# A change to a kernel

A Trainium2 kernel in raw Bass. Each change is traced through the code before it is run; then its result is given, and at the end why.

## The inputs

From the reference program:

~~~python
kernel_name = 'mk_metaformer_d1_conv_nchw256_r4_01f3b1'
~~~

The reference program's inputs, by name, type and shape:

~~~text
x: float32 [8, 64, 32, 32]
L0_conv_Wqkv: float32 [192, 64]
L0_conv_bqkv: float32 [192]
L0_conv_Wout: float32 [64, 64]
L0_conv_bout: float32 [64]
L0_ffn_Wr: float32 [64, 8]
L0_ffn_br: float32 [8]
L0_ffn_W1: float32 [8, 64, 128]
L0_ffn_b1: float32 [8, 128]
L0_ffn_W2: float32 [8, 128, 64]
L0_ffn_b2: float32 [8, 64]
L0_ffn_gamma: float32 [64]
L0_ffn_beta: float32 [64]
~~~

## The kernel

This version passes the check below. Parts that the changes do not touch are left out, as marked.

~~~python
from contextlib import ExitStack
import concourse.bass as bass
from concourse import mybir
from concourse.alu_op_type import AluOpType as ALU
F32 = mybir.dt.float32
F16 = mybir.dt.float16
BF16 = mybir.dt.bfloat16
U32 = mybir.dt.uint32
ACT = mybir.ActivationFunctionType
AX_X = mybir.AxisListType.X
P = 128
B, C, N = 8, 64, 1024
NP = B // 2
CH = N // P
G2 = 2 * CH
HALF = N // 2
HEADS = 8
D = C // HEADS
E, F = 8, 128
TOP = 2
# ... lines 21 to 29 left out
def offsets(cols):
    at, out = 0, {}
# ... lines 32 to 38 left out
def build_program(nc, x_tok, x_cha, small, w12, consts, constb, out):
    with ExitStack() as ctx:
        def sb(name, shape, dt=F32):
            return ctx.enter_context(nc.sbuf_tensor(name, shape, dt))
        def sem(name):
            return ctx.enter_context(nc.semaphore(name))
# ... lines 45 to 50 left out
        T = sb("T", [P, NP, N])
# ... lines 52 to 55 left out
        HI = sb("HI", [P, NP, N], F16)
        LO = sb("LO", [P, NP, N], F16)
        ST = sb("ST", [P, B, N], F16)
        H = sb("H", [P, 2, 2, N])
# ... lines 60 to 64 left out
        w1hl = sb("w1hl", [P, E, 2, F], F16)
        w2c = sb("w2c", [P, E * C])
        b2c = sb("b2c", [P, E])
        bst = sb("bst", [P, NP, CH, 6])
        v1 = sb("v1", [P, NP * G2])
        rt1 = sb("rt1", [P, NP, G2])
# ... lines 71 to 81 left out
        cbs = sb("cbs", [P, B])
        RW = sb("RW", [P, 2, HALF])
        bst2 = sb("bst2", [P, NP, CH, 6])
        v2 = sb("v2", [P, NP * G2])
        nwt = sb("nwt", [P, 3, NP * G2])
        r2 = sb("r2", [P, NP, G2])
        v3 = sb("v3", [P, NP, G2])
        r3 = sb("r3", [P, NP, G2])
        rd = sb("rd", [P, 2, G2])
# ... lines 91 to 97 stand in the diff
        rx = sb("rx", [P, 2, (E + 1) * B])
        rsm = sb("rsm", [P, 8, B])
        m8 = sb("m8", [P, B, 8])
        i8 = sb("i8", [P, B, 8], U32)
        wk = sb("wk", [P, B, TOP])
        w1g = sb("w1g", [P, 2, TOP, 2, 2, F], F16)
        w2g = sb("w2g", [P, 2, 2, TOP, C])
        iota = sb("iota", [P, E])
        i8f = sb("i8f", [P, TOP, B])
        hot = sb("hot", [P, TOP, B * E])
        hb = sb("hb", [P, 3, B * E])
        b1s = sb("b1s", [P, TOP, B])
        wz = sb("wz", [P, HALF], BF16)
# ... lines 111 to 115 left out
        def cf(name, p0=0, p1=P):
            a, b = OFF_C[name]
            return cst[p0:p1, a:b]
# ... lines 119 to 124 left out
            return ap.rearrange("p (q h b) -> p h q b", h=2, b=2)
        WQ, WK = slice(0, C), slice(C, 2 * C)
        pA = ctx.enter_context(nc.psum_tensor("pA", [P, N], F32))
        pB = ctx.enter_context(nc.psum_tensor("pB", [P, N], F32))
        pC = ctx.enter_context(nc.psum_tensor("pC", [P, N], F32))
# ... lines 130 to 136 stand in the diff
        def pair_view(ap):
            return ap.rearrange("p (l c) -> p l c", l=2)
        ps_g = [q[:, 0:2 * G1] for q in small_bank]
        ps_p1 = [pair_view(q[:, 260:388]) for q in small_bank]
        ps_vb = [pair_view(q[:, 0:128]) for q in small_bank]
        ps_s = [pair_view(q[:, 128:256]) for q in small_bank]
        ps_aw = pB[:, 0:HALF]
# ... lines 144 to 153 stand in the diff
        s_x = [sem(f"s_x{p}") for p in range(NP)]
        s_ut = [sem(f"s_ut{p}") for p in range(NP)]
        s_fin = [sem(f"s_fin{i}") for i in range(2 * NP)]
# ... lines 157 to 164 stand in the diff
        def split3(engine, link, b, n, src, done):
            to = slice(b, b + n)
            link(engine.tensor_copy(R3[:, to, 0, :], src))
            engine.tensor_tensor(rd[:, to, :], src, R3[:, to, 0, :], ALU.subtract)
            link(engine.tensor_tensor(R3[:, to, 1, :], src, R3[:, to, 0, :], ALU.subtract))
            engine.tensor_tensor(R3[:, to, 2, :], rd[:, to, :], R3[:, to, 1, :], ALU.subtract).then_inc(done, 1)
        def add_residual(engine, queue, p, h):
            queue.wait_ge(s["vv"], 2 * p + h + 1)
            queue.wait_ge(s["tbeta"], p + 1)
            cols = slice(h * HALF, (h + 1) * HALF)
            engine.tensor_tensor(OUT[:, p, cols], V[:, p, cols], T[:, p, cols], ALU.add).then_inc(s_fin[2 * p + h], 1)
        @block.sync
        def _(sp):
# ... lines 178 to 186 left out
            for p in range(NP):
                for half, src, done in ((0, HI, s["hi"]), (1, LO, s["lo"])):
                    sp.wait_ge(done, 2 * p + 2)
                    for h in range(2):
                        sp.dma_start(ST[half * C:(half + 1) * C, 2 * p:2 * p + 2, h * HALF:(h + 1) * HALF],
                                     src[h * C:(h + 1) * C, p, :].rearrange("c (b n) -> c b n", b=2)
                                     ).then_inc(s_st[p], 16)
# ... lines 194 to 202 left out
        def _(act):
            for p in range(2):
                act.dma_start(XT[:, p, HALF:N], x_tok[:, p, HALF:N]).then_inc(s_xh[p][1], 16)
# ... lines 206 to 208 left out
            for p in range(NP):
                for b in range(2):
                    act.dma_start(X[C:P, p, b * HALF:(b + 1) * HALF],
                                  x_cha[b * C:(b + 1) * C, p, HALF:N]).then_inc(s_x[p], 16)
            def evac_gram(g):
                act.wait_ge(s["gram"], g + 1)
                nc.scalar.copy(Gs[:, g, :], ps_g[g]).then_inc(s["gs"], 1)
            def evac_u(p):
                act.wait_ge(s["tb"], p + 1)
                nc.scalar.copy(U[:, p, :], ut[:, :]).then_inc(s["u"], 1)
# ... lines 219 to 224 left out
            def evac_b1(g):
                act.wait_ge(s["b1"], g + 1)
                nc.scalar.copy(B1s[:, g, :, :], ps_b1[g]).then_inc(s["b1s"], 1)
            def evac_mt(g):
                act.wait_ge(s["mt"], g + 1)
                nc.scalar.copy(MTs[:, 2 * g:2 * g + 2, :], ps_mt[g]).then_inc(s["mts"], 1)
            def split_w1(h):
                act.wait_ge(s["w1p"], h + 1)
                src = ps_w1[h].rearrange("p (e f) -> p e f", f=F)
# ... lines 234 to 239 stand in the diff
                nc.scalar.copy(HI[:, p, cols], UF[:, p, cols]).then_inc(s["hi"], 1)
            def add_beta(p):
                nc.scalar.activation(T[:, p, :], T[:, p, :], ACT.Identity, bias=w("beta")).then_inc(s["tbeta"], 1)
            act.wait_ge(s["wcp"], 1)
            nc.scalar.mul(wTc[:, WQ], ps_aw[:, 0:C], D ** -0.5)
            nc.scalar.copy(wTc[:, C:3 * C], ps_aw[:, C:3 * C])
            nc.scalar.mul(bqs[:, :], w("bq"), D ** -0.5)
            nc.scalar.copy(b2c[:, :], ps_aw[:, 260:260 + E])
            act.wait_ge(s["wrz"], 1)
            for h in range(2):
                nc.scalar.copy(wrbd[h * C:(h + 1) * C, h * E:(h + 1) * E],
                               ps_aw[h * C:(h + 1) * C, 3 * C:3 * C + E]).then_inc(s["wrd"], 1)
            nc.scalar.copy(wvc[:, :], ps_aw[:, 300:300 + C]).then_inc(s["wcv"], 1)
            act.wait_ge(s["bvz"], 1)
            act.wait_ge(s_wsm, 16)
            for b in range(2):
                nc.scalar.copy(bvbd[b * C:(b + 1) * C, b:b + 1], w("bv", b * C, (b + 1) * C)).then_inc(s["bvd"], 1)
# ... lines 257 to 262 left out
            evac_gram(1)
            evac_u(3)
            evac_b1(0)
            evac_mt(0)
            softmax_exp(1)
# ... lines 268 to 273 stand in the diff
            round_hi(0, 1)
# ... lines 275 to 285 stand in the diff
            def half_tanh():
# ... lines 287 to 295 stand in the diff
                act.wait_ge(s["b1d"], k + 1)
                return b1s[:, k, 2 * p + b:2 * p + b + 1]
            def gelu(p, k, b):
                step = TOP * p + k
                bias = gelu_bias(p, k, b)
                act.wait_ge(s["mm1"], 2 * step + b + 1)
                if step >= 2:
                    act.wait_ge(s["mm2"], step - 1)
                nc.scalar.activation(H[:, step % 2, b, :], h_ps[b][:, :], ACT.Gelu, bias=bias,
                                     scale=1.0 / (S_U * S_W)).then_inc(s["gelu"], 1)
            def square_z(p):
                act.wait_ge(s["mm2"], TOP * (p + 1))
# ... lines 308 to 310 left out
                for n, b in enumerate((1, 0)):
                    if n:
                        act.wait_ge(s["zs"], 2 * p + 1)
                    cols = slice(b * HALF, (b + 1) * HALF)
                    nc.scalar.activation(SQ[:, p % 2, cols], y_ps[:, cols], ACT.Square,
                                         bias=c2[:, 2 * p + b:2 * p + b + 1]).then_inc(s["sq3"], 1)
            def evac_rows3(p):
# ... lines 318 to 320 left out
                nc.scalar.copy(RW[:, p % 2, 0:HALF // 2], pM[:, 0:HALF // 2]).then_inc(s["rw3"], 1)
            for step in range(TOP * NP):
                p, k = step // TOP, step % TOP
                if k == 1 and p >= 1:
                    square_z(p - 1)
                gelu(p, k, 0)
# ... lines 327 to 345 left out
        def _(pool):
# ... lines 347 to 351 left out
            nc.gpsimd.memset(wz[:, :], 1.0).then_inc(s["wz"], 1)
            nc.gpsimd.memset(UT[:, :, :, 0:P + 2:P + 1], 1.0).then_inc(s["ones"], 1)
            nc.gpsimd.memset(bvbd[:, :], 0.0).then_inc(s["bvz"], 1)
            def low(p, b):
                pool.wait_ge(s["hi"], 2 * p + b + 1)
                cols = slice(b * HALF, (b + 1) * HALF)
                nc.gpsimd.tensor_tensor(LO[:, p, cols], UF[:, p, cols], HI[:, p, cols],
                                        ALU.subtract).then_inc(s["lo"], 1)
            def low_w1(h):
                pool.wait_ge(s["w1f"], h + 1)
                e = slice(h * E // 2, (h + 1) * E // 2)
                nc.gpsimd.tensor_tensor(w1hl[:, e, 1, :],
                                        w1f[:, h * HALF:(h + 1) * HALF].rearrange("p (e f) -> p e f", f=F),
                                        w1hl[:, e, 0, :], ALU.subtract).then_inc(s["w1l"], 1)
            def load_expert(p, k, b):
                return nc.gpsimd.value_load(i8[0:1, 2 * p + b, k:k + 1], min_val=0, max_val=E - 1)
            def gather_w1(p, k, b, expert):
                if p >= 2:
                    pool.wait_ge(s["mm1"], 2 * TOP * (p - 1))
                nc.gpsimd.tensor_copy(w1g[:, p % 2, k, b, :, :], w1hl[:, bass.ds(expert, 1), :, :]).then_inc(s["w1g"], 1)
            def load_experts(p):
                pool.wait_ge(s["top"], 2)
                experts = [[load_expert(p, k, b) for b in range(2)] for k in range(TOP)]
                for k in range(TOP):
                    for b in range(2):
                        gather_w1(p, k, b, experts[k][b])
                return experts
            def gather_w2(p, experts):
                if p >= 2:
                    pool.wait_ge(s["mm2"], TOP * (p - 1))
                for k in range(TOP):
                    for b in range(2):
                        nc.gpsimd.tensor_tensor(w2g[:, p % 2, b, k, :], w2c[:, bass.ds(experts[k][b] * C, C)],
                                                wk[:, 2 * p + b, k:k + 1].broadcast_to([P, C]),
                                                ALU.mult).then_inc(s["g2"], 1)
            nc.gpsimd.memset(wrbd[:, :], 0.0).then_inc(s["wrz"], 1)
            nc.gpsimd.memset(brz[:, :], 0.0).then_inc(s["brzz"], 1)
            nc.gpsimd.memset(ones_m[:, :], 1.0 / (S_U * N)).then_inc(s["onesm"], 1)
# ... lines 390 to 393 left out
            nc.gpsimd.tensor_copy(brz[:, :].rearrange("p (b k e) -> p b k e", b=4, e=E)[:, :, 0, :],
                                  w("br").unsqueeze(1).broadcast_to([P, 4, E])).then_inc(s["brz"], 1)
            low_w1(0)
            low_w1(1)
            low(0, 0)
            low(0, 1)
            pool.wait_ge(s["top"], 1)
            pool.wait_ge(s["w1h"], 2)
# ... lines 402 to 411 stand in the diff
            low(1, 1)
            gather_w2(1, load_experts(1))
            for p in range(2, NP):
                low(p, 0)
# ... lines 416 to 431 left out
        def _(dve):
            count = [0]
            def link(ins, between=None):
                count[0] += 1
                ins.then_inc(s["dve"], 1)
                if between:
                    between()
                dve.wait_ge(s["dve"], count[0])
            def rsqrt(v, m, out, done, between=None, at=0):
                y, t, q = (nwt[:, i, at:at + m] for i in range(3))
                link(nc.vector.tensor_scalar(y.bitcast(U32), v.bitcast(U32), -0.5, float(0x5F3759DF), ALU.mult,
                                             ALU.add), between)
                link(nc.vector.tensor_tensor(t, y, y, ALU.mult), between)
# ... lines 445 to 451 left out
                nc.vector.scalar_tensor_tensor(out=out, in0=t, scalar=RS_A3, in1=y, op0=ALU.add,
                                               op1=ALU.mult).then_inc(done, 1)
            def token_stats(p, j):
                if p < 2 and j % (CH // 2) == 0:
                    dve.wait_ge(s_xh[p][j // (CH // 2)], 16)
# ... lines 457 to 461 left out
            def rstd1(p, n, between=None):
                cols = slice(p * G2, (p + n) * G2)
# ... lines 464 to 466 left out
            def scale1(p):
                dve.wait_ge(s["pow1"], max(p, 1))
                for j0 in (0, CH // 2):
                    j1 = j0 + CH // 2
                    nc.vector.tensor_tensor(
# ... lines 472 to 474 left out
                        .broadcast_to([P, CH // 2, 2, C]), ALU.mult).then_inc(s_ut[p], 1)
            def att_p1(g):
# ... lines 477 to 485 left out
                link(nc.vector.scalar_tensor_tensor(out=vbs[:, g, 1, :, :], in0=vbs[:, g, 0, :, :],
                                                    scalar=bqs[:, 0:1],
                                                    in1=cf("mask").unsqueeze(1).broadcast_to([P, 2, C]),
                                                    op0=ALU.mult, op1=ALU.add))
            def att_scores(g):
                dve.wait_ge(s["s_ps"], g + 1)
                link(nc.vector.tensor_tensor(sm[:, g, :, :], vbs[:, g, 1, :, :], ps_s[g], ALU.add))
                nc.vector.tensor_reduce(nmx[:, g, :], sm[:, g, :, :], AX_X, ALU.max, negate=True).then_inc(s["sms"], 1)
            def att_probs(g):
                dve.wait_ge(s["exs"], g + 1)
                link(nc.vector.reciprocal(ssum[:, g, 1, :], ssum[:, g, 0, :]))
                nc.vector.tensor_tensor(A[:, g, :, :], Ex[:, g, :, :],
                                        ssum[:, g, 1, :].unsqueeze(2).broadcast_to([P, 2, C]),
                                        ALU.mult).then_inc(s["a_sb"], 1)
            def att_bias(g):
                dve.wait_ge(s["mts"], g + 1)
                nc.vector.tensor_tensor(cbs[:, 4 * g:4 * g + 4], w("bout").broadcast_to([P, 4]), ps_cb[g],
                                        ALU.add).then_inc(s["cbs"], 1)
            def residual1(p, batches=(0, 1)):
                dve.wait_ge(s["cbs"], p // 2 + 1)
                dve.wait_ge(s_x[p], 64)
                for b in batches:
                    cols, i = slice(b * HALF, (b + 1) * HALF), 2 * p + b
                    dve.wait_ge(s["conv"], i + 1)
                    nc.vector.scalar_tensor_tensor(out=T[:, p, cols], in0=cv[:, cols], scalar=cbs[:, i:i + 1],
                                                   in1=X[:, p, cols], op0=ALU.add, op1=ALU.add).then_inc(s["t"], 1)
            def turned_stats(p, b):
                dve.wait_ge(s["tt"], 2 * p + b + 1)
                for j in range(b * CH // 2, (b + 1) * CH // 2):
                    last = nc.vector.bn_stats(bst2[:, p, j, :],
                                              tt[:, j * P:(j + 1) * P].rearrange("p (h c) -> p c h", h=2))
                last.then_inc(s["bt"], 1)
            def rstd2():
                dve.wait_ge(s["bt"], 2 * NP)
                dve.wait_ge(s["pow1"], NP - 1)
                link(nc.vector.tensor_scalar(v2[:, :].rearrange("p (k h) -> p k h", h=2), square_sums(bst2, 0, NP),
# ... lines 522 to 534 stand in the diff
                                            ps_lg[g][:, 0:2 * P].rearrange("p (b k e) -> p b e k", b=4, e=E),
                                            AX_X)
            def normal2(p, b):
                i = 2 * p + b
                dve.wait_ge(s["rb"], i + 1)
                cols = slice(b * HALF, (b + 1) * HALF)
                nc.vector.tensor_tensor(UF[:, p, cols], T[:, p, cols], rb[p][b], ALU.mult).then_inc(s["uf"], 1)
            for p in range(2):
                for j in range(CH):
# ... lines 544 to 548 left out
            for j in range(CH):
# ... lines 550 to 552 left out
            def stats_between():
                if seen[0] < CH:
# ... lines 555 to 558 left out
            while seen[0] < CH:
# ... lines 560 to 571 left out
            att_bias(0)
            att_scores(1)
            residual1(0)
            att_probs(1)
            residual1(1)
# ... lines 577 to 586 stand in the diff
            rstd2()
            weigh_scores(0)
            weigh_scores(1)
            normal2(0, 0)
            read_logits(0).then_inc(s["lr"], 1)
            link(read_logits(1))
            dve.wait_ge(s["lr"], 1)
            def be(ap):
                return ap.rearrange("p (b e) -> p b e", e=E)
            def over_e(ap):
                return ap.unsqueeze(2).broadcast_to([P, B, E])
            link(nc.vector.tensor_reduce(rsm[:, 0, :], be(rout[:, 0, :]), AX_X, ALU.max))
            nc.vector.tensor_tensor(be(rout[:, 1, :]), be(rout[:, 0, :]), over_e(rsm[:, 0, :]),
                                    ALU.subtract).then_inc(s["rx1"], 1)
            normal2(0, 1)
            dve.wait_ge(s["rexp1"], 1)
            link(nc.vector.reduce_sum(rsm[:, 1, :], be(rout[:, 2, :]), AX_X))
            link(nc.vector.reciprocal(rsm[:, 2, :], rsm[:, 1, :]))
            link(nc.vector.tensor_tensor(be(rout[:, 0, :]), be(rout[:, 2, :]), over_e(rsm[:, 2, :]), ALU.mult))
            link(nc.vector.reduce_sum(rsm[:, 3, :], rout[:, 0, :].rearrange("p (b e) -> p e b", e=E), AX_X))
            link(nc.vector.reciprocal(rsm[:, 4, :], rsm[:, 3, :]))
            link(nc.vector.tensor_scalar(rsm[:, 5, :], rsm[:, 4, :], CAPACITY / N, 1.0, ALU.mult, ALU.min))
            link(nc.vector.tensor_tensor(be(rout[:, 3, :]), be(rout[:, 0, :]),
                                         rsm[:, 5, :].unsqueeze(1).broadcast_to([P, B, E]), ALU.mult))
            def largest(i):
                return nc.vector.max(m8[:, i, :], rout[:, 3, i * E:(i + 1) * E])
            def indices(i):
                return nc.vector.max_index(i8[:, i, :], m8[:, i, :], rout[:, 3, i * E:(i + 1) * E])
# ... lines 615 to 617 left out
            indices(1).then_inc(s["top"], 1)
# ... lines 619 to 622 left out
            nc.vector.tensor_tensor(be(rx[:, 0, 0:B * E]), be(rout[:, 3, :]),
                                    m8[:, :, 0:1].broadcast_to([P, B, E]), ALU.subtract).then_inc(s["rx2"], 1)
            normal2(1, 0)
            dve.wait_ge(s["rexp2"], 1)
            link(nc.vector.tensor_scalar(rx[:, 0, :], rx[:, 1, :], -1.0, 1.0, ALU.mult, ALU.add))
            link(nc.vector.reciprocal(rx[:, 1, :], rx[:, 0, :]))
            link(nc.vector.reduce_sum(rsm[:, 0, :], be(rx[:, 1, 0:B * E]), AX_X))
            link(nc.vector.tensor_scalar(rsm[:, 1, :], rsm[:, 0, :], E / 2.0, None, ALU.subtract))
# ... lines 631 to 643 stand in the diff
            dve.wait_ge(s["top"], 2)
            dve.wait_ge(s["iota"], E)
            for k in range(TOP):
                last = nc.vector.tensor_copy(i8f[:, k, :], i8[:, :, k])
            link(last)
            for k in range(TOP):
                last = nc.vector.tensor_tensor(be(hot[:, k, :]), iota[:, :].unsqueeze(1).broadcast_to([P, B, E]),
                                               over_e(i8f[:, k, :]), ALU.is_equal)
            link(last)
            for k in range(TOP):
                last = nc.vector.tensor_tensor(be(hb[:, k, :]), be(hot[:, k, :]),
                                               w("b1T").unsqueeze(1).broadcast_to([P, B, E]), ALU.mult)
            link(last)
            for k in range(TOP):
                nc.vector.reduce_sum(b1s[:, k, :], be(hb[:, k, :]), AX_X).then_inc(s["b1d"], 1)
            dve.wait_ge(s["wkd"], 1)
            dve.wait_ge(s["b1d"], TOP)
            for k in range(TOP):
                last = nc.vector.tensor_tensor(be(hb[:, k, :]), be(hot[:, k, :]), over_e(wk[:, :, k]), ALU.mult)
            link(last)
            link(nc.vector.tensor_tensor(hb[:, 2, :], hb[:, 0, :], hb[:, 1, :], ALU.add))
            link(nc.vector.tensor_tensor(be(hb[:, 0, :]), be(hb[:, 2, :]),
                                         b2c[:, :].unsqueeze(1).broadcast_to([P, B, E]), ALU.mult))
            nc.vector.reduce_sum(c2[:, :], be(hb[:, 0, :]), AX_X).then_inc(s["c2d"], 1)
            dve.wait_ge(s["c2d"], 1)
            def evac_z(p):
                dve.wait_ge(s["mm2"], TOP * (p + 1))
                for b in range(2):
                    if b:
                        dve.wait_ge(s["sq3"], 2 * p + 1)
                    cols, i = slice(b * HALF, (b + 1) * HALF), 2 * p + b
                    nc.vector.tensor_scalar(ZS[:, p, cols], y_ps[:, cols], c2[:, i:i + 1], w("gamma"),
                                            ALU.add, ALU.mult).then_inc(s["zs"], 1)
            def rstd3(p):
                dve.wait_ge(s["mom3"], p + 1)
                pm = moments_of(pM)
                nc.vector.tensor_scalar(by_half(v3[:, p, :]), pm[:, 0], RSQRT, RSQRT * EPS_T, ALU.mult,
                                        ALU.add).then_inc(s["red3"], 1)
                dve.wait_ge(s["red3"], p + 1)
                if p == 0:
                    dve.wait_ge(s["pow2"], 1)
# ... lines 685 to 692 left out
            def scale_z(p, h):
                dve.wait_ge(s["rb3"], 2 * p + h + 1)
                cols = slice(h * HALF, (h + 1) * HALF)
                nc.vector.tensor_tensor(V[:, p, cols], ZS[:, p, cols], rb3[p][h], ALU.mult).then_inc(s["vv"], 1)
# ... lines 697 to 717 left out
        def _(pe):
            mm = nc.tensor.matmul
            def half(ap, b):
                return ap[b * C:(b + 1) * C]
# ... lines 722 to 737 left out
                    last = nc.tensor.transpose(ut[:, j * P:(j + 1) * P], UT[:, p, j, 1:P + 1], cf("ident"))
# ... lines 739 to 756 left out
            def att_b1(g):
                pe.wait_ge(s["a_sb"], g + 1)
                for l in range(2):
                    for b in range(2):
                        last = mm(half(ps_b1[g][:, l, :], b), half(A[:, g, l, :], b), half(w("woT"), b),
                                  start=True, stop=True)
                last.then_inc(s["b1"], 1)
            def att_mt(g):
                pe.wait_ge(s["b1s"], g + 1)
                for l in range(2):
                    for b in range(2):
                        mm(half(ps_mt[g][:, l, :], b), half(wvc[:, :], b), half(B1s[:, g, l, :], b),
                           start=True, stop=True)
                pe.wait_ge(s["bvd"], 2)
                for l in range(2):
                    for h in range(2):
                        last = mm(half(ps_cb[g][:, 2 * l:2 * l + 2], h), B1s[:, g, l, :], bvbd[:, :],
                                  start=True, stop=True)
                last.then_inc(s["mt"], 1)
            def conv(p, b):
                pe.wait_ge(s["mts"], p // 2 + 1)
                pe.wait_ge(s["u"], p + 1)
                if p >= 1:
                    pe.wait_ge(s["t"], 2 * p + b - 1)
                for h in range(2):
                    last = mm(half(cv[:, b * HALF:(b + 1) * HALF], h), half(MTs[:, p, :], b),
                              half(U[:, p, h * HALF:(h + 1) * HALF], b), start=True, stop=True)
                last.then_inc(s["conv"], 1)
            def turn_t(p, b):
                pe.wait_ge(s["t"], 2 * p + b + 1)
                if p == 0:
                    pe.wait_ge(s["u"], NP)
                else:
                    pe.wait_ge(s["bt"], 2 * p + b - 1)
                for j in range(b * CH // 2, (b + 1) * CH // 2):
                    last = nc.tensor.transpose(tt[:, j * P:(j + 1) * P], T[:, p, j * P:(j + 1) * P], cf("ident"))
# ... lines 793 to 804 stand in the diff
                    last = mm(bank[32 * q:32 * (q + 1), k * 256:(k + 1) * 256], cf("mean2"),
                              src[:, q * 256:(q + 1) * 256], start=True, stop=True)
                return last
            def moment_columns(bank, n, rw, done):
                for k in range(n):
                    last = nc.tensor.transpose(bank[:, k * P:(k + 1) * P], rw[:, k * P:(k + 1) * P], cf("ident"))
                last.then_inc(done, 1)
            def turn(dst, l):
                return nc.tensor.transpose(dst, R3[:, l, :, :].rearrange("p k g -> p (k g)"), cb("identb"))
            def spread(dst, j0, n, p):
                for k in range(n):
                    j = j0 + k
                    last = mm(dst[:, k * P:(k + 1) * P], cb("sel")[0:3 * G2, j * P:(j + 1) * P],
                              RR[:, p % 2, :], start=True, stop=True)
                return last
            def spread2(p, b):
# ... lines 821 to 830 stand in the diff
                else:
                    pe.wait_ge(s["uf"], 2 + b + 1)
                for k in range(CH // 2):
                    for h in range(2):
                        i = 2 * (b * CH // 2 + k) + h
# ... lines 836 to 850 stand in the diff
            def spread3(p, h):
                pe.wait_ge(s["rr3"], p + 1)
                if 2 * p + h >= 1 and p < NP - 1:
                    pe.wait_ge(s["vv"], 2 * p + h)
                spread(rb3[p][h], h * CH // 2, CH // 2, p).then_inc(s["rb3"], 1)
            def centre_w1(h):
                pe.wait_ge(s_w12, 16)
                mm(ps_w1[h], cf("cend", 0, C), w12_sb[0:C, h * HALF:(h + 1) * HALF], start=True,
                   stop=True).then_inc(s["w1p"], 1)
            def centre_w2():
                pe.wait_ge(s["w1h"], 2)
                pe.wait_ge(s["w1f"], 2)
                for e in range(E):
                    last = mm(ps_w2[:, e * C:(e + 1) * C], w12_sb[C:P, e * F:(e + 1) * F], cf("cend", C, P)[:, 0:C],
                              start=True, stop=True)
                last.then_inc(s["w2p"], 1)
            def warm_up(n):
                pe.wait_ge(s["wz"], 1)
                for _ in range(n):
# ... lines 870 to 876 stand in the diff
            mm(ps_aw[:, 0:3 * C + E], cf("cen2"), w("wT"), start=True, stop=True)
            mm(ps_aw[:, 260:260 + E], cf("cen2"), w("b2T"), start=True, stop=True)
            for b in range(2):
                last = mm(half(ps_aw[:, 300:300 + C], b), half(w("wvT"), b), half(cf("cend"), b)[:, 0:C],
                          start=True, stop=True)
# ... lines 882 to 899 left out
            conv(0, 0)
            conv(0, 1)
            centre_w1(1)
            conv(1, 0)
            conv(1, 1)
            att_b1(1)
            turn_t(0, 0)
# ... lines 907 to 924 stand in the diff
            spread2(0, 1)
            for b in range(2):
# ... lines 927 to 954 stand in the diff
                if p >= 1:
                    pe.wait_ge(s["zs"], 2 * p)
                    pe.wait_ge(s["sq3"], 2 * p)
                pe.wait_ge(s_st[p], 64)
                for b in range(2):
# ... lines 960 to 979 stand in the diff
            def rows3(p):
                pe.wait_ge(s["sq3"], 2 * p + 2)
                if p >= 1:
                    pe.wait_ge(s["red3"], p)
                moment_rows(pM, 0, SQ[:, p % 2, :]).then_inc(s["row3"], 1)
            def columns3(p):
                pe.wait_ge(s["rw3"], p + 1)
                moment_columns(pM, 2, RW[:, p % 2, :], s["mom3"])
            def turn3(p):
                pe.wait_ge(s["s3"], p + 1)
# ... lines 990 to 1000 stand in the diff
                    rows3(q + 1)
                if odd and q >= 0:
# ... lines 1003 to 1019 stand in the diff
                    turn3((step - 4) // TOP)
def kernel(x, L0_conv_Wqkv, L0_conv_bqkv, L0_conv_Wout, L0_conv_bout, L0_ffn_Wr, L0_ffn_br, L0_ffn_W1, L0_ffn_b1,
           L0_ffn_W2, L0_ffn_b2, L0_ffn_gamma, L0_ffn_beta):
    import ml_dtypes
# ... lines 1024 to 1029 left out
    def rows(a):
        return np.broadcast_to(np.asarray(a)[None, :], (P, a.shape[0]))
    wqkv, bqkv, wout = np.asarray(L0_conv_Wqkv), np.asarray(L0_conv_bqkv), np.asarray(L0_conv_Wout)
    parts = {
        "wT": twice(np.concatenate([wqkv.T, np.asarray(L0_ffn_Wr)], axis=1)),
        "wvT": twice(wqkv[2 * C:].T), "bk": rows(bqkv[C:2 * C]),
        "woT": twice(wout.T.reshape(D, HEADS, C).transpose(1, 0, 2).reshape(C, C)),
        "b2T": twice(np.asarray(L0_ffn_b2).T), "b1T": np.asarray(L0_ffn_b1).T, "br": rows(L0_ffn_br),
# ... lines 1038 to 1045 left out
    x_tok = np.ascontiguousarray(np.asarray(x).reshape(NP, 2, C, CH, P).transpose(4, 0, 3, 1, 2).reshape(P, NP, N))
    x_cha = np.ascontiguousarray(np.asarray(x).reshape(NP, P, N).transpose(1, 0, 2))
# ... lines 1048 to 1076 left out
~~~

## The check

Each version is built for the chip and then run in the instruction-level simulator with its race detector on. The run must end, and the outputs must be finite and agree with the reference within bounds. A version can fail by a data race, a semaphore race, a deadlock, NaN or inf, wrong values, a read of memory that it has not written, or a refusal by the build. The simulator fills memory that was never written with NaN and refuses most reads of bytes that still belong to an earlier tile. The race detector takes semaphore waits and drains, with what follows from them, as order. Queue order serves between TensorE's matmuls and transposes, except in the row-tile case below; on another engine it does not order a compute instruction's write after an earlier compute instruction's read, whatever the distance. It also counts as data races, when nothing orders them, two engines on one PSUM bank and 32-partition quadrant, reads included; two matmuls from different row tiles of one tiling mode into one bank and quadrant; and two Pool instructions in which different Q7 cores both read or both write the same 16 partitions, the cores being counted from each operand's start partition. A wait on an engine's compute instruction covers its earlier compute instructions. Most reads of SBUF or PSUM bytes last written under another tensor's name are refused, padding included.

## Change 1, to the kernel above

~~~diff
--- before.py
+++ after.py
@@ -91,7 +91,8 @@
         R3 = sb("R3", [P, 2, 3, G2], BF16)
         RR = sb("RR", [3 * G2, 2, P], BF16)
         sw = sb("sw", [P, NP * P])
-        wrbd = sb("wrbd", [P, 2 * E])
+        wrbd = sb("wrbd", [P, 32])
+        SR = sb("SR", [P, 2, 2 * P])
         brz = sb("brz", [P, 2 * P])
         ones_m = sb("ones_m", [P, P])
         rout = sb("rout", [P, 4, B * E])
@@ -130,7 +131,7 @@
         pS = ctx.enter_context(nc.psum_tensor("pS", [P, HALF], F32))
         pM = ctx.enter_context(nc.psum_tensor("pM", [P, HALF], F32))
         ut, cv, tt = pA, pC, pA
-        rb = [[pB[:, 0:HALF], pB[:, HALF:N]], [pM[:, :], pS[:, :]], [pC[:, 0:HALF], pC[:, HALF:N]], [pM[:, :], pS[:, :]]]
+        rb = [[pB[:, HALF:N], pA[:, HALF:N]], [pS[:, :], pM[:, :]], [pC[:, 0:HALF], pC[:, HALF:N]], [pS[:, :], pM[:, :]]]
         h_ps, y_ps = [pA, pB], pC
         G1 = P + 2
         small_bank = [pS, pB]
@@ -144,10 +145,10 @@
         ps_b1, ps_mt, ps_cb = ps_p1, ps_vb, [q[:, 388:392] for q in small_bank]
         ps_w1 = [pM[:, :], pB[:, HALF:N]]
         ps_w2 = pB[:, HALF:N]
-        ps_sc = pM
+        ps_st, ps_sc = pM, [pS, pB]
         ps_rt3 = [q[0:3 * G2, 0:P // 2].bitcast(BF16) for q in (pS, pS, pS, pB)]
         rb3 = [[pS[:, :], pS[:, :]]] * (NP - 1) + [[pB[:, HALF:N], pA[:, HALF:N]]]
-        ps_lg = [pS, pA[:, 0:HALF]]
+        ps_lg = [pM, pA[:, 0:HALF]]
         s_cst, s_cstb, s_wsm, s_w12 = sem("s_cst"), sem("s_cstb"), sem("s_wsm"), sem("s_w12")
         s_xt = [sem(f"s_xt{p}") for p in range(NP)]
         s_xh = [[sem(f"s_xh{p}{h}") for h in range(2)] for p in range(2)]
@@ -157,8 +158,8 @@
         s_st = [sem(f"s_st{p}") for p in range(NP)]
         s_out = [sem(f"s_out{p}") for p in range(NP)]
         names = ("ones wz iota onesm brzz brz wrz wrd w1f wcp wcv bvz bvd gram gs tb u p1 p1s s_ps sms exs a_sb b1 b1s mt mts "
-                 "cbs conv t w1p w1h w1l w2p w2v pow1 tt bt sc red2 pow2 rb uf hi lo lgm lg lr rexp1 rexp2 "
-                 "half_tanh rx1 rx2 rx3 wkd top w1g_first w1g "
+                 "cbs conv t st sr w1p w1h w1l w2p w2v pow1 tt bt sc red2 pow2 rb uf hi lo lgm lg lr rexp1 rexp2 "
+                 "half_tanh rx1 rx2 rx3 wkd top w1g "
                  "g2 b1d c2d mm1 gelu mm2 zs sq3 row3 rw3 mom3 red3 pow3 s3 rt3 rr3 rb3 vv tbeta dve pool").split()
         s = {n: sem("s_" + n) for n in names}
         block = ctx.enter_context(nc.Block())
@@ -234,6 +235,11 @@
                 e = slice(h * E // 2, (h + 1) * E // 2)
                 nc.scalar.mul(w1hl[:, e, 0, :], src, S_W).then_inc(s["w1h"], 1)
                 nc.scalar.mul(w1f[:, h * HALF:(h + 1) * HALF], ps_w1[h], S_W).then_inc(s["w1f"], 1)
+            def evac_scores(p):
+                act.wait_ge(s["st"], p + 1)
+                if p >= 2:
+                    act.wait_ge(s["sc"], p - 1)
+                nc.scalar.copy(SR[:, p % 2, :], ps_st[:, 0:2 * P]).then_inc(s["sr"], 1)
             def round_hi(p, b):
                 act.wait_ge(s["uf"], 2 * p + b + 1)
                 cols = slice(b * HALF, (b + 1) * HALF)
@@ -268,6 +274,8 @@
             split_w1(1)
             evac_b1(1)
             evac_mt(1)
+            for p in range(NP):
+                evac_scores(p)
             act.wait_ge(s["w2p"], 1)
             nc.scalar.copy(w2c[:, :], ps_w2).then_inc(s["w2v"], 1)
             round_hi(0, 0)
@@ -275,11 +283,6 @@
             act.wait_ge(s["rx1"], 1)
             nc.scalar.activation(rout[:, 2, :], rout[:, 1, :], ACT.Exp).then_inc(s["rexp1"], 1)
             nc.scalar.activation(gtab[:, :], w("bout"), ACT.Gelu)
-            act.wait_ge(s["top"], 1)
-            first = {(0, 0): nc.scalar.value_load(i8[0:1, 0, 0:1], min_val=0, max_val=E - 1)}
-            act.wait_ge(s["w1h"], 2)
-            act.wait_ge(s["w1l"], 2)
-            nc.scalar.copy(w1g[:, 0, 0, 0, :, :], w1hl[:, bass.ds(first[0, 0], 1), :, :]).then_inc(s["w1g_first"], 1)
             act.wait_ge(s["rx2"], 1)
             nc.scalar.activation(rx[:, 1, :], rx[:, 0, :], ACT.Tanh, scale=0.5).then_inc(s["rexp2"], 1)
             round_hi(1, 0)
@@ -287,9 +290,8 @@
                 act.wait_ge(s["rx3"], 1)
                 nc.scalar.activation(rsm[:, 7, :], rsm[:, 6, :], ACT.Tanh, scale=0.5).then_inc(s["half_tanh"], 1)
             def first_expert(k, b):
-                if (k, b) not in first:
-                    first[k, b] = nc.scalar.value_load(i8[0:1, b, k:k + 1], min_val=0, max_val=E - 1)
-                return first[k, b]
+                act.wait_ge(s["top"], 1)
+                return nc.scalar.value_load(i8[0:1, b, k:k + 1], min_val=0, max_val=E - 1)
             def gelu_bias(p, k, b):
                 if p == 0:
                     return w("b1T")[:, bass.ds(first_expert(k, b), 1)]
@@ -402,10 +404,11 @@
             pool.wait_ge(s["w1l"], 2)
             pool.wait_ge(s["w2v"], 1)
             experts = [[0, 0], [0, 0]]
-            for k, b in ((0, 1), (1, 0), (1, 1)):
-                experts[k][b] = load_expert(0, k, b)
-                gather_w1(0, k, b, experts[k][b])
-            experts[0][0] = load_expert(0, 0, 0)
+            for b in range(2):
+                experts[1][b] = load_expert(0, 1, b)
+                gather_w1(0, 1, b, experts[1][b])
+            for b in range(2):
+                experts[0][b] = load_expert(0, 0, b)
             low(1, 0)
             pool.wait_ge(s["wkd"], 1)
             gather_w2(0, experts)
@@ -522,13 +525,15 @@
                                              RSQRT / (C * S_U ** 2), RSQRT * EPS_T / S_U ** 2, ALU.mult, ALU.add))
                 rsqrt(v2[:, :], NP * G2, r2[:, :, :].rearrange("p n k -> p (n k)"), s["pow2"])
             def weigh_scores(g):
-                dve.wait_ge(s["sc"], NP)
+                dve.wait_ge(s["sc"], 2 * g + 2)
                 dve.wait_ge(s["pow2"], 1)
-                cols = slice(2 * g * P, (2 * g + 2) * P)
-                nc.vector.tensor_tensor(sw[:, cols].rearrange("p (k e) -> p k e", e=E),
-                                        ps_sc[:, cols].rearrange("p (k e) -> p k e", e=E),
-                                        r2[:, 2 * g:2 * g + 2, :].rearrange("p n k -> p (n k)").unsqueeze(2)
-                                        .broadcast_to([P, 2 * G2, E]), ALU.mult).then_inc(s["lgm"], 1)
+                for p in range(2 * g, 2 * g + 2):
+                    src = ps_sc[g][:, p % 2 * 2 * P:(p % 2 + 1) * 2 * P].rearrange("p (j r) -> p j r", r=32)[:, :, 0:2 * E]
+                    last = nc.vector.tensor_tensor(sw[:, p * P:(p + 1) * P].rearrange("p (j h e) -> p j h e", h=2, e=E),
+                                                   src.rearrange("p j (h e) -> p j h e", h=2),
+                                                   r2[:, p, :].rearrange("p (j h) -> p j h", h=2).unsqueeze(3)
+                                                   .broadcast_to([P, CH, 2, E]), ALU.mult)
+                last.then_inc(s["lgm"], 1)
             def read_logits(g):
                 dve.wait_ge(s["lg"], g + 1)
                 return nc.vector.reduce_sum(rout[:, 0, 4 * g * E:(4 * g + 4) * E].rearrange("p (b e) -> p b e", e=E),
@@ -577,10 +582,10 @@
             turned_stats(0, 0)
             att_bias(1)
             turned_stats(0, 1)
+            residual1(2)
             turned_stats(1, 0)
-            residual1(2)
+            residual1(3)
             turned_stats(1, 1)
-            residual1(3)
             for p in range(2, NP):
                 for b in range(2):
                     turned_stats(p, b)
@@ -631,13 +636,13 @@
             link(nc.vector.reciprocal(rsm[:, 2, :], rsm[:, 1, :]))
             nc.vector.scalar_tensor_tensor(out=rsm[:, 6, :], in0=rx[:, 1, B * E:], scalar=1.0, in1=rsm[:, 2, :],
                                            op0=ALU.subtract, op1=ALU.mult).then_inc(s["rx3"], 1)
+            dve.wait_ge(s["half_tanh"], 1)
+            nc.vector.tensor_scalar(wk[:, :, 0], rsm[:, 7, :], -0.5, 0.5, ALU.mult, ALU.add)
+            nc.vector.tensor_scalar(wk[:, :, 1], rsm[:, 7, :], 0.5, 0.5, ALU.mult, ALU.add).then_inc(s["wkd"], 1)
             normal2(1, 1)
             for i in range(2, B):
                 last = indices(i)
             last.then_inc(s["top"], 1)
-            dve.wait_ge(s["half_tanh"], 1)
-            nc.vector.tensor_scalar(wk[:, :, 0], rsm[:, 7, :], -0.5, 0.5, ALU.mult, ALU.add)
-            nc.vector.tensor_scalar(wk[:, :, 1], rsm[:, 7, :], 0.5, 0.5, ALU.mult, ALU.add).then_inc(s["wkd"], 1)
             for p in range(2, NP):
                 for b in range(2):
                     normal2(p, b)
@@ -793,12 +798,24 @@
                 last.then_inc(s["tt"], 1)
             def scores(p):
                 pe.wait_ge(s["t"], 2 * p + 2)
-                pe.wait_ge(s["wrd"], 2)
                 if p == 0:
+                    pe.wait_ge(s["wrd"], 2)
+                    pe.wait_ge(s["w1h"], 1)
                     pe.wait_ge(s["w1f"], 1)
-                for j in range(CH):
-                    last = mm(ps_sc[:, p * P + j * 2 * E:p * P + (j + 1) * 2 * E], T[:, p, j * P:(j + 1) * P], wrbd[:, :],
+                else:
+                    pe.wait_ge(s["sr"], p)
+                for q in range(4):
+                    chunks = T[:, p, :].rearrange("p (b q n) -> p q b n", b=2, q=4)[:, q]
+                    last = mm(ps_st[32 * q:32 * (q + 1), 0:2 * P].rearrange("p (b n) -> p b n", b=2), wrbd[:, :], chunks,
                               start=True, stop=True)
+                last.then_inc(s["st"], 1)
+            def turn_scores(p):
+                pe.wait_ge(s["sr"], p + 1)
+                pe.wait_ge(s["cbs"], p // 2 + 1)
+                pe.wait_ge(s["mts"], p // 2 + 1)
+                for b in range(2):
+                    at = (p % 2 * 2 + b) * P
+                    last = nc.tensor.transpose(ps_sc[p // 2][:, at:at + P], SR[:, p % 2, b * P:(b + 1) * P], cf("ident"))
                 last.then_inc(s["sc"], 1)
             def moment_rows(bank, k, src):
                 for q in range(4):
@@ -821,10 +838,9 @@
                 pe.wait_ge(s["pow2"], 1)
                 if p == 0:
                     pe.wait_ge(s["w2v"], 1)
-                    pe.wait_ge(s["cbs"], 2)
-                    pe.wait_ge(s["mts"], 2)
+                    pe.wait_ge(s["bt"], 2 * NP)
                 elif p == 1:
-                    pe.wait_ge(s["lgm"], 2)
+                    pe.wait_ge(s["lgm"], 1)
                     pe.wait_ge(s["rx1"], 1)
                 elif p == 2:
                     pe.wait_ge(s["t"], 2 * NP)
@@ -836,15 +852,15 @@
                         last = mm(half(rb[p][b][:, k * P:(k + 1) * P], h), r2[:, p, i:i + 1].broadcast_to([P, C]),
                                   cf("ident"), start=True, stop=True)
                 last.then_inc(s["rb"], 1)
-            def logits(g):
-                cols = slice(2 * g * P, (2 * g + 2) * P)
+            def bias_logits(g):
                 pe.wait_ge(s["brz"], 1)
                 if g == 0:
-                    pe.wait_ge(s["cbs"], 1)
-                    pe.wait_ge(s["mts"], 1)
+                    pe.wait_ge(s["sr"], NP)
                 else:
                     pe.wait_ge(s["bt"], 2 * NP)
                 mm(ps_lg[g][:, 0:2 * P], cf("ident"), brz[:, :], start=True, stop=False)
+            def logits(g):
+                cols = slice(2 * g * P, (2 * g + 2) * P)
                 pe.wait_ge(s["lgm"], g + 1)
                 pe.wait_ge(s["onesm"], 1)
                 mm(ps_lg[g][:, 0:2 * P], ones_m[:, :], sw[:, cols], start=False, stop=True).then_inc(s["lg"], 1)
@@ -870,7 +886,7 @@
                     mm(pM[:, :], wz[:, 0:P], wz[:, :], start=True, stop=True)
             def keep_awake(n):
                 for _ in range(n):
-                    mm(pA[:, HALF:N], wz[:, 0:P], wz[:, :], start=True, stop=True)
+                    mm(pB[:, 0:HALF], wz[:, 0:P], wz[:, :], start=True, stop=True)
             warm_up(20)
             pe.wait_ge(s_cst, 16)
             pe.wait_ge(s_wsm, 16)
@@ -907,18 +923,26 @@
             att_mt(1)
             turn_t(0, 1)
             conv(2, 0)
+            conv(2, 1)
             turn_t(1, 0)
-            conv(2, 1)
+            scores(0)
             conv(3, 0)
             turn_t(1, 1)
             conv(3, 1)
-            scores(0)
+            turn_scores(0)
+            scores(1)
+            turn_t(2, 0)
+            turn_t(2, 1)
+            turn_scores(1)
+            scores(2)
+            turn_t(3, 0)
+            turn_t(3, 1)
+            turn_scores(2)
+            scores(3)
             centre_w2()
-            for p in range(2, NP):
-                for b in range(2):
-                    turn_t(p, b)
-                scores(p - 1)
-            scores(3)
+            turn_scores(3)
+            bias_logits(0)
+            bias_logits(1)
             spread2(0, 0)
             logits(0)
             logits(1)
@@ -927,28 +951,34 @@
                 spread2(1, b)
             for b in range(2):
                 spread2(2, b)
-            pe.wait_ge(s["bt"], 2 * NP)
-            keep_awake(8)
-            def up(step):
+            pe.wait_ge(s["lgm"], 2)
+            keep_awake(6)
+            pe.wait_ge(s["w1h"], 2)
+            pe.wait_ge(s["w1l"], 2)
+            def first_up(b):
+                pe.wait_ge(s["top"], 1)
+                expert = nc.tensor.value_load(i8[0:1, b, 0:1], min_val=0, max_val=E - 1)
+                if b == 0:
+                    pe.wait_ge(s_st[0], 64)
+                for a in range(2):
+                    for h in range(2):
+                        cols = slice(h * HALF, (h + 1) * HALF)
+                        last = mm(h_ps[b][:, cols], w1hl[:, bass.ds(expert, 1), a, :], ST[:, b, cols],
+                                  start=(a == 0), stop=(a == 1))
+                last.then_inc(s["mm1"], 1)
+            def up(step, b):
                 p, k = step // TOP, step % TOP
-                for b in range(2):
-                    if step == 0 and b == 0:
-                        pe.wait_ge(s["w1g_first"], 1)
-                    else:
-                        pe.wait_ge(s["w1g"], 2 * step + b)
-                    if step >= 1:
-                        pe.wait_ge(s["gelu"], 2 * (step - 1) + b + 1)
-                    elif b == 1:
-                        pe.wait_ge(s["uf"], 2)
-                    for n, (a, src, done) in enumerate(((0, HI, s["hi"]), (1, HI, s["hi"]), (0, LO, s["lo"]))):
-                        if k == 0 and n != 1:
-                            pe.wait_ge(done, 2 * p + b + 1)
-                        for h in range(2):
-                            last = mm(h_ps[b][:, h * HALF:(h + 1) * HALF],
-                                      w1g[h * C:(h + 1) * C, p % 2, k, b, a, :],
-                                      src[h * C:(h + 1) * C, p, b * HALF:(b + 1) * HALF],
-                                      start=(n == 0), stop=(n == 2))
-                    last.then_inc(s["mm1"], 1)
+                pe.wait_ge(s["w1g"], 2 * step + b - 1)
+                pe.wait_ge(s["gelu"], 2 * (step - 1) + b + 1)
+                for n, (a, src, done) in enumerate(((0, HI, s["hi"]), (1, HI, s["hi"]), (0, LO, s["lo"]))):
+                    if k == 0 and n != 1:
+                        pe.wait_ge(done, 2 * p + b + 1)
+                    for h in range(2):
+                        last = mm(h_ps[b][:, h * HALF:(h + 1) * HALF],
+                                  w1g[h * C:(h + 1) * C, p % 2, k, b, a, :],
+                                  src[h * C:(h + 1) * C, p, b * HALF:(b + 1) * HALF],
+                                  start=(n == 0), stop=(n == 2))
+                last.then_inc(s["mm1"], 1)
             def residual3(p):
                 if p == 0:
                     pe.wait_ge(s["uf"], 6)
@@ -960,20 +990,16 @@
                     for h in range(2):
                         mm(half(y_ps[:, b * HALF:(b + 1) * HALF], h), cb("cenr"),
                            ST[:, 2 * p + b, h * HALF:(h + 1) * HALF], start=True, stop=False)
-            def down(step, between=None):
+            def down(step, b):
                 p, k = step // TOP, step % TOP
-                if k == 0:
-                    residual3(p)
-                pe.wait_ge(s["gelu"], 2 * (step + 1))
-                pe.wait_ge(s["g2"], 2 * (step + 1))
-                for b in range(2):
-                    for h in range(2):
-                        last = mm(half(y_ps[:, b * HALF:(b + 1) * HALF], h), w2g[:, p % 2, b, k, :],
-                                  H[:, step % 2, b, h * HALF:(h + 1) * HALF],
-                                  start=False, stop=(k == TOP - 1))
-                    if b == 0 and between:
-                        between()
-                last.then_inc(s["mm2"], 1)
+                pe.wait_ge(s["gelu"], 2 * step + b + 1)
+                pe.wait_ge(s["g2"], 2 * step + b + 1)
+                for h in range(2):
+                    last = mm(half(y_ps[:, b * HALF:(b + 1) * HALF], h), w2g[:, p % 2, b, k, :],
+                              H[:, step % 2, b, h * HALF:(h + 1) * HALF],
+                              start=False, stop=(k == TOP - 1))
+                if b == 1:
+                    last.then_inc(s["mm2"], 1)
             def keep_awake_at_end(n):
                 for _ in range(n):
                     mm(h_ps[0][:, 0:HALF], cb("identb"), cb("sel")[:, 0:HALF], start=True, stop=True)
@@ -990,11 +1016,19 @@
                 if 1 <= p < NP - 1:
                     pe.wait_ge(s["vv"], 2 * p)
                 turn(ps_rt3[p], p % 2).then_inc(s["rt3"], 1)
-            for step in range(TOP * NP + 4):
+            for b in range(2):
+                first_up(b)
+            up(1, 0)
+            residual3(0)
+            down(0, 0)
+            up(1, 1)
+            down(0, 1)
+            for step in range(2, TOP * NP + 4):
                 q, odd = (step - 5) // TOP, step % TOP
                 if step < TOP * NP:
-                    up(step)
-                if step == 0:
+                    for b in range(2):
+                        up(step, b)
+                if step == TOP:
                     for b in range(2):
                         spread2(3, b)
                 if step > TOP * NP and odd and q + 1 < NP:
@@ -1003,17 +1037,18 @@
                     spread3(q, 0)
                 if step < TOP * NP and odd and q + 1 >= 0:
                     rows3(q + 1)
-                def between():
-                    if step > TOP * NP and odd and q + 1 < NP:
-                        columns3(q + 1)
-                    if odd and q >= 0:
-                        spread3(q, 1)
-                    if step < TOP * NP and odd and q + 1 >= 0:
-                        columns3(q + 1)
-                if 1 <= step <= TOP * NP:
-                    down(step - 1, between)
-                else:
-                    between()
+                if step <= TOP * NP:
+                    if step % TOP == 1:
+                        residual3(step // TOP)
+                    down(step - 1, 0)
+                if step > TOP * NP and odd and q + 1 < NP:
+                    columns3(q + 1)
+                if odd and q >= 0:
+                    spread3(q, 1)
+                if step < TOP * NP and odd and q + 1 >= 0:
+                    columns3(q + 1)
+                if step <= TOP * NP:
+                    down(step - 1, 1)
                 if not odd and 0 <= (step - 4) // TOP < NP:
                     if step >= TOP * NP:
                         keep_awake_at_end(7 if step == TOP * NP else 9)
~~~

### Trace

1. Hunks in order.
   - `wrbd` widens to 32 columns; new `SR` [P, 2, 256] F32.
   - `rb` is remapped: p0 to pB upper and pA upper, p1 and p3 to pS, pM.
   - `ps_st` = pM, `ps_sc` = [pS, pB], `ps_lg[0]` = pM.
   - Semaphores `st` and `sr` are added, `w1g_first` removed.
   - ACT gains `evac_scores` and loses the first gather; `first_expert` waits `top` and loads.
   - Pool gathers only k=1 for p=0.
   - `weigh_scores` reads the new layout; DVE order changes for `residual1` and `wkd`.
   - PE: transposed `scores`, `turn_scores`, `bias_logits`, new waits in `spread2`, `keep_awake` on pB lower, `first_up`, per-b `up` and `down`, `spread2(3)` at step 2.

2. Layout of the scores. `wrbd` is lhsT [128, 32], the moving part is [128, 2, 128], and the output is partitions 32q to 32q+31, columns 0 to 255. T's column is b*512+q*128+n, so the chunk is j = 4b+q. After the transpose, column b*128+32q+r is 32j+r, which matches `"p (j r) -> p j r", r=32`, cut to 16 = (h e). `r2[:, p, :]` as (j h) has 16 entries. Values land where the old code had them.

3. Does any part of `wrbd` or `SR` stay unwritten? Pool does `memset(wrbd[:, :], 0.0)` over all 32 columns; ACT waits `wrz`, then fills columns 0 to 15, and PE waits `wrd` 2. The four q matmuls cover all 128 rows of pM 0 to 255, so the copy fills `SR[:, p % 2, :]` completely. The four matmuls use every row (K=128) and differ only in column tile, which the Trainium skill's PSUM page lets share a bank.

4. Reuse of `SR` and pM. `scores(p)` waits `sr` p for p≥1, so ACT has read pM. `evac_scores(2)` waits `sc` 1 and `evac_scores(3)` waits `sc` 2, so the transposes have read their slots. The first write to pM waits `w1h` 1 and `w1f` 1, both ACT readers of `ps_w1[0]`. This place is ordered.

5. Can the interleaving stick? PE runs conv(2,0), conv(2,1) (`t` 3, 4), turn_t(1,0) (`bt` 1), scores(0), conv(3,0) (`t` 5), turn_t(1,1) (`bt` 2), conv(3,1) (`t` 6). DVE runs turned_stats(0,0), (0,1), residual1(2), turned_stats(1,0), residual1(3), turned_stats(1,1). residual1(2) needs conv 5 and 6, issued before turn_t(1,0); residual1(3) needs conv 7 and 8, and conv(3,1) wants only `t` 6 and the PE work before it `bt` 2. ACT reaches evac_scores(0) after evac_mt(1), whose matmuls precede conv(2,0). Then turn_scores(0) gives `sc` 1, scores(1) `st` 2, and so on to 4. No cycle.

6. pS and pB as score banks. turn_scores(0) waits `cbs` 1 and `mts` 1, the last readers of group 0's bank; for p=2, `cbs` 2 and `mts` 2 cover pB lower. `weigh_scores(g)` waits `sc` 2g+2, so no write shares the bank with its read. `spread2(1)` overwrites pS after `lgm` 1, and pM after `rx1`, which DVE issues behind `dve.wait_ge(s["lr"], 1)`. `keep_awake` on pB lower follows `lgm` 2.

7. Split logits. bias_logits(0) opens pM after `sr` 4, bias_logits(1) opens pA lower after `bt` 8. Before `logits` only spread2(0,0) runs, in pB upper, so neither bank's written bits are cleared mid-group. pB upper waits `w2v`; pA upper waits `bt` 8.

8. `first_up`. ST[c, b, h*512+n] holds HI in the lower 64 partitions and LO in the upper, so K=128 with w1hl's a=0 then a=1 gives both weight parts on both data parts; the old sum lacked only the tiny low-low term. Is w1hl alike on both halves? Old `up` reads `w1g[h * C:(h + 1) * C]` for equal channels, so it must be. Waits: `w1h` 2, `w1l` 2, `s_st[0]` 64 (four DMAs of 16), `top` 1. pA upper was read by normal2(0,1), which precedes the HI/LO behind the DMA; pA lower by read_logits(1), before `top`. pB lower is under `lgm` 2. The register-indexed stationary operand [P, 1, F] is new in form; fp16, in SBUF, from an engine-local load. The printed code uses the same `bass.ds(expert, 1)` slice as an operand, though on Pool; no printed rule refuses it on PE.

9. Counts of `w1g`. Pool increments 2 for p=0, then 4 per pair. `up(1,0)` waits 1, `up(1,1)` 2, `up(2,0)` 3, `up(7,1)` 14 = 2+12. p=0 `up` at k=1 skips the hi/lo waits, but `s_st[0]` 64 already follows `lo` 2. The gather for p=2 waits `mm1` 4, which is steps 0 and 1.

10. `down(step, b)` waits `gelu` and `g2` at 2*step+b+1, matching the increment order (k, b). `mm2` rises only at b=1, so its count per step is unchanged. residual3 runs before down at steps 1, 3, 5, 7, as k == 0 did.

11. Does moving `spread2(3)` to step 2 hang or race? It follows up(2,1), which needs `gelu` 4, from step 1, whose bias is `b1T` for p=0 and does not need `b1d`. It waits `uf` 3 and 4, which frees pS and pM. normal2(3,·) then lets DVE reach `b1d`, which the gelus need only from step 2 on. rows3(0) writes pM after `sq3` 2; square_z's second half waits `zs` 1, which DVE issues after normal2(3,1). ACT's in-loop `round_hi` calls stand in left-out lines; a call for p=3 before step 1's gelus would hang, and nothing printed shows one.

12. The earlier `wkd`: DVE now waits `half_tanh` before normal2(1,1). ACT needs only `rx3` for it, and before it round_hi(1,0), `uf` 3, already issued. Where ACT calls `half_tanh()` and `round_hi(1, 1)` is left out; were round_hi(1,1) first, the two would wait on each other. Pool places gather_w2(0) before `low(1, 1)`, which fits either. gelu(0,0,0) needs only first_up(0), which does not need `wkd`.

13. Weighed: bank moves, counts, layout and waits all close in print. The residual risk is a hang through the unseen ACT order around `half_tanh`, or a refusal of the dynamic stationary operand. The riskiest new access is `first_up` writing pA and pB, closed by `pe.wait_ge(s_st[0], 64)` with `lgm` 2 and `top` 1. The forecast is a pass.

Verdict before the run: it passes the check (chance of passing: 75 in 100).

### Result

The version passed the check.

## Why change 1 passed

A near version deadlocked:

~~~text
DeadlockException: Deadlock detected!
simulate(): machine quiescent with 17 timeline(s) still parked — deadlock:
  core 0 I-1010: parked on SemWait { wait: SyncWait { sync_type: semaphore, id: 174, ant_name: Some("s_tt"), wait_mode: sem_ge_imm, wait_value: Some(7), wait_reg: None }, receive_overhead_ns: 7 }
  core 0 I-1543: parked on SemWait { wait: SyncWait { sync_type: semaphore, id: 167, ant_name: Some("s_sr"), wait_mode: sem_ge_imm, wait_value: Some(2), wait_reg: None }, receive_overhead_ns: 12 }
[cut]
~~~

From that version to this one:

~~~diff
--- before.py
+++ after.py
@@ -275,9 +275,8 @@
             evac_b1(1)
             evac_mt(1)
-            evac_scores(0)
+            for p in range(NP):
+                evac_scores(p)
             act.wait_ge(s["w2p"], 1)
             nc.scalar.copy(w2c[:, :], ps_w2).then_inc(s["w2v"], 1)
-            for p in range(1, NP):
-                evac_scores(p)
             round_hi(0, 0)
             round_hi(0, 1)
~~~

The place that the near version broke is the ACT queue order around `evac_scores`. On PE, `turn_scores(1)` waits `sr` 2, and `centre_w2()`, the only printed source of `w2p`, comes after `scores(3)`. Ahead of `centre_w2()` PE waits for `sr` up to 3 only, since `turn_scores(3)`, which waits `sr` 4, stands after it. ACT must therefore issue `evac_scores(0)` to `evac_scores(2)` before `act.wait_ge(s["w2p"], 1)`. The lines `for p in range(NP):` and `evac_scores(p)` standing ahead of that wait do so.

The near version put only `evac_scores(0)` ahead of it. There `sr` stops at 1. PE runs `scores(1)`, `turn_t(2, 0)` and `turn_t(2, 1)`, so `tt` reaches 6, and stops at `turn_scores(1)`, which waits `sr` p+1 = 2. ACT stops at `w2p` 1, which PE cannot reach. The message shows PE's end of the cycle and a DVE wait held up behind it: a wait `s_sr` >= 2 (I-1543, likely `turn_scores(1)`) and `s_tt` >= 7 (I-1010, likely `turned_stats(3, 0)`, as 2*3+0+1 = 7). The cut part hides the `w2p` wait, but the differing lines leave no other.

The rule comes from the code: each queue stops at its first unmet wait, so the order of waits on two queues must not cross. In this version `evac_scores(2)` and `(3)` wait `sc` 1 and 2, both already issued by PE before `scores(2)` and `scores(3)`, so no cycle forms.

On a chip. No chip run of this version is shown, and a pass in the simulator leaves that open.

The trace in hindsight. The forecast was right. Step 5 decided the real risk, but only partly: it follows `conv`, `t` and `bt`, then says "and so on to 4. No cycle." It names neither `w2p` nor that `centre_w2()` follows `scores(3)`, so the crossing that hung the near version went untested; the conclusion is true.

Step 13 is false in "waits all close in print": steps 11 and 12 leave open the ACT order of `half_tanh()`, `round_hi(1, 1)` and the p=3 `round_hi`, on left-out lines. Its riskiest access, `first_up`, is not where the near version broke.

Recounted numbers in steps 4, 9 and 10 hold. The pass settles in the simulator the doubts of 8 (dynamic stationary operand), 11 and 12.

To carry over. When a change adds a chain that hands work back and forth between PE and ACT, list both queues' waits in order and check that no ACT wait ahead of a needed evacuation depends on PE work issued after the wait for that evacuation.
